# A change to a kernel

A Trainium2 kernel in raw Bass. Each change is traced through the code before it is run; then its result is given, and at the end why.

## The inputs

The reference program's inputs, by name, type and shape:

~~~text
L0_attn_x: float32 [1, 1024, 256]
L0_attn_wq: float32 [256, 256]
L0_attn_wk: float32 [256, 256]
L0_attn_wv: float32 [256, 256]
L0_attn_wo: float32 [256, 256]
L0_ffn_gate_weight: float32 [64, 256]
L0_ffn_w_gate: float32 [64, 256, 96]
L0_ffn_w_up: float32 [64, 256, 96]
L0_ffn_w_down: float32 [64, 96, 256]
~~~

## The kernel

This version passes the check below. Parts that the changes do not touch are left out, as marked.

~~~python
import math
from contextlib import ExitStack
import concourse.bass as bass
from concourse import mybir
F32 = mybir.dt.float32
F32R = mybir.dt.float32r
BF16 = mybir.dt.bfloat16
I32 = mybir.dt.int32
U32 = mybir.dt.uint32
ALU = mybir.AluOpType
ACT = mybir.ActivationFunctionType
AX = mybir.AxisListType
P = 128
N = 1024
D = 256
NT = N // P
DC = D // P
H = 16
DK = D // H
HG = 4
G = H // HG
VW = 32
E = 64
K = 8
I = 96
ROW = 320
EXP, DEST, WGT = D, D + K, D + 2 * K
LROW = D + 3 * K
# ... lines 29 to 33 left out
PAIRS = N * K
# ... lines 35 to 41 left out
NB = 2 * EG
# ... lines 43 to 45 left out
BOUNDED = "the tables are made with first slots clamped to PAIRS and experts to E - 1"
B_BANKS, PV_BANKS, A_BANKS = (0, 1, 2), (3, 4), (5, 6, 7)
T_BANKS, GU_BANKS, DOWN_BANKS, LATE_A_BANKS = (0, 1), (2, 3), (4, 5), (6, 7)
HALF = N // 2
CT = NT // 2
# ... lines 51 to 56 stand in the diff
CHOOSE_STEP, RANK_STEP, WEIGHT_STEP, SCATTER_STEP = 1, 9, 10, 11
SORT_STEP = 12
# ... lines 59 to 65 stand in the diff
HEAD_ROWS = 4 * DK
MAX_ROWS = HEAD_ROWS + 2
SLOTS = 3
def spares_until(q):
    return sum(SPARE_TILES[:max(q, 0)])
# ... lines 71 to 75 left out
def key_tiles(c):
    return list(range((c + 1) * CT))
B_STEPS = [(g, c, kt) for g, c in BLOCKS for kt in key_tiles(c)]
def first_step(m):
    return B_STEPS.index(BLOCKS[m] + (0,))
def last_step(m):
    return first_step(m) + len(key_tiles(BLOCKS[m][1])) - 1
def queries(s):
    g, c, kt = B_STEPS[s]
    return max(kt * P - c * HALF, 0), HALF
def on_diagonal(s):
    g, c, kt = B_STEPS[s]
    return kt >= c * CT
def attention_order():
    stream = []
    for m, (g, c) in enumerate(BLOCKS):
        units = [("max", g, i, j, u) for i in range(c * CT, (c + 1) * CT) for j in range(HG)
                 for u in range(len(a_units(i)))]
        lag = 0 if m == 1 else NEG_LAG
        if m:
            units.insert(lag, ("neg",) + BLOCKS[m - 1])
        stream += units
    stream.append(("neg",) + BLOCKS[-1])
    order, taken = [], 0
    def ahead(count):
        nonlocal taken
        while stream and (taken < count or stream[0][0] == "neg"):
            order.append(stream.pop(0))
            taken += order[-1][0] == "max"
    def others(s):
        here = []
        if CHOOSE_STEP <= s < CHOOSE_STEP + NT:
            here.append(("choose", s - CHOOSE_STEP))
        if s == RANK_STEP:
            here += [("total",), ("ranks",)]
        if s == SORT_STEP:
            here += [("sort", 0), ("sort", 1), ("sorted",)]
        if s == WEIGHT_STEP:
            here.append(("weights",))
        if s in TILE_STEPS:
            n = TILE_STEPS.index(s)
            here.append(("tiles", n) if n < 5 else ("table",))
        here += [("post", m) for m in range(EARLY_BLOCKS - 1) if last_step(m) + LAG + 1 == s]
        here += [("sum", SUM_STEPS.index(s))] if s in SUM_STEPS else []
        here += [("post", EARLY_BLOCKS - 1)] if s == LATE_POST_STEP else []
        here += [("post", EARLY_BLOCKS)] if s == POST_STEP else []
        if OUT_STEP <= s < OUT_STEP + 2:
# ... lines 123 to 128 stand in the diff
            extra = others(s)
            if s < end:
# ... lines 131 to 136 stand in the diff
                    if j % 2 == 1 or s == end - 1:
                        order.extend(extra[:1])
                        extra = extra[1:]
                order.extend(extra)
            else:
                order.append(("pv", s - LAG))
                order.extend(extra)
    middle = first_step(EARLY_BLOCKS)
    late = stream.index(("max", G - 1, 0, 0, 0))
    stream, late_stream = stream[:late], stream[late:]
    stream.append(late_stream.pop(late_stream.index(("neg",) + BLOCKS[EARLY_BLOCKS - 1])))
    steps(0, middle)
    assert not stream
# ... lines 150 to 163 stand in the diff
    order += [("T", "spare", i) for i in range(SPARE_TILES[0])]
    for n in range(E + DOWN_LAG):
        q, j = divmod(n, EG)
        if n < E:
            order.append(("GU", n))
        if n + 2 < E:
            order.append(("T", "tile", n + 2))
        if j == 2:
            order += [("T", "spare", i) for i in range(spares_until(q + 1), spares_until(q + 2))]
        if n < E:
            order.append(("hidden", n))
            order += late_stream[:1]
            late_stream = late_stream[1:]
        if n >= DOWN_LAG:
            order.append(("D", "tile", n - DOWN_LAG))
        if j == 1 and q:
            order += [("D", "spare", i) for i in range(spares_until(q - 1), spares_until(q))]
    assert not late_stream
    order.append(("leftovers",))
    return order
def wait_turn(eng, semaphore, value):
    if not isinstance(value, int) or value > 0:
        eng.wait_ge(semaphore, value)
def build(nc, x, cos, sin, w_in, w_out, w_gu, w_down, out):
    ctx = ExitStack()
    with ctx:
        def sb(name, shape, dt=F32):
            return ctx.enter_context(nc.sbuf_tensor(name, shape, dt))
        def sem(name):
            return ctx.enter_context(nc.semaphore(name))
# ... lines 194 to 196 left out
        qk_parts = dram("qk_parts", [2 * D, 2, N])
        slots = dram("slots", [PAIRS + CAP, ROW])
        y_all = dram("y_all", [PAIRS + (NB + 2) * P, D])
        x_sb = sb("x_sb", [P, NT, D])
        rows = sb("rows", [P, NT, ROW])
        w_out_sb = sb("w_out_sb", [P, DC, D])
        ident = sb("ident", [P, P])
# ... lines 204 to 210 left out
        zero = sb("zero", [P, ROW])
# ... lines 212 to 218 left out
        qz = [sb("qz0", [P, 2, HG, HALF], F32R)]
        kz = [sb("kz0", [P, 2, HG, HALF], F32R)]
        second = ExitStack()
        qz.append(second.enter_context(nc.sbuf_tensor("qz1", [P, 2, HG, HALF], F32R)))
        kz.append(second.enter_context(nc.sbuf_tensor("kz1", [P, 2, HG, HALF], F32R)))
        second.close()
        ring = [sb("tile_bufs", [P, 2 * 2 * HG * HALF])]
        mx = sb("mx", [P, 2, 2, HG, CT])
        mx_low = sb("mx_low", [P, 2, HG, CT])
        neg_hi = sb("neg_hi", [HG * CT, 2, 2, P], F32R)
        neg_lo = sb("neg_lo", [HG * CT, 2, 2, P], F32R)
        probs = sb("probs", [P, P_SLOTS, HG, HALF])
        att_raw = sb("att_raw", [P, 2, HALF])
        rec = sb("rec", [P, 4, HG])
        att = sb("att", [P, NT, D])
# ... lines 234 to 284 left out
        attT = rows[:, :, :].rearrange("p t r -> p (t r)")[:, 0:DC * N].rearrange("p (c n) -> p c n", c=DC)
# ... lines 286 to 296 left out
        is_exp = sb("is_exp", [P, 3, EG + 2, K])
# ... lines 298 to 302 left out
        xg_more = sb("xg_more", [P, 1, LROW])
        front = ExitStack()
        def front_sb(name, shape, dt=F32):
            return front.enter_context(nc.sbuf_tensor(name, shape, dt))
# ... lines 307 to 309 left out
        xnT = front_sb("xnT", [P, DC, N])
# ... lines 311 to 315 left out
        qz.append(third.enter_context(nc.sbuf_tensor("qz2", [P, 2, HG, HALF], F32R)))
        kz.append(third.enter_context(nc.sbuf_tensor("kz2", [P, 2, HG, HALF], F32R)))
        third.close()
        ring.append(sb("tile_bufs_b", [P, 2 * 2 * HG * HALF]))
# ... lines 320 to 322 left out
        def spare_rows(i):
            q, s = SPARES[i]
            return xg_more[:, 0, :] if s else xg[q % RING][:, EG, :]
        def row_loads(q):
            return 16 * sum(EG * (1 + SPARE_TILES[r]) for r in range(q % RING, q + 1, RING))
        def weight_loads(q):
            return 16 * EG * (q // RING + 1)
        y_in = [region(ring[t // EG], t % EG * K * D, K, D) for t in range(NT)]
        ps = ctx.enter_context(nc.psum_tensor("ps", [P, 8, 512], F32))
# ... lines 332 to 338 left out
        s_zero = sem("zeros_ready")
        s_blank = [sem(f"spare_rows_zeroed{b}") for b in range(SLOTS)]
# ... lines 341 to 349 left out
        s_projv = sem("v_projected")
        s_vlog = sem("v_and_logits_out")
        s_rope = sem("rope_products")
        s_rot = sem("qk_rotated")
# ... lines 354 to 360 stand in the diff
        s_mx = sem("maxima_ready")
        s_neg = sem("negmax_ready")
        s_negd = [[sem(f"negmax_placed{b}{c}") for c in range(2)] for b in range(SLOTS)]
        s_bp = sem("scores_made")
        s_be = sem("probs_ready")
        s_pv = sem("pv_done")
        s_acc = sem("att_out")
        s_att = sem("att_normalised")
# ... lines 369 to 390 left out
        s_wr = [sem(f"tile_written{u}") for u in range(NB)]
        s_wrx = [sem(f"spare_written{u}") for u in range(2)]
        s_yl = [sem(f"results_loaded{t}") for t in range(NT)]
        s_sum = sem("results_summed")
# ... lines 395 to 416 stand in the diff
        d_no = {unit: n for n, unit in enumerate(d_order)}
        TILES = len(t_order)
        assert TILES == len(d_order) == E + len(SPARES)
        def of_quad(numbers, q):
            if q < 0:
                return 0
            return 1 + max([numbers["tile", n] for n in range(EG * q, EG * (q + 1))]
                           + [numbers["spare", i] for i in range(spares_until(q), spares_until(q + 1))])
# ... lines 425 to 432 stand in the diff
            xv = x.rearrange("(t p) d -> t p d", p=P)
            w_in_rows = w_in.rearrange("(c p) n -> p c n", p=P)
            for t in range(NT):
                sp.dma_start(x_sb[:, t, :], xv[t]).then_inc(s_x[t], 16)
# ... lines 437 to 439 left out
            sp.dma_start(w_out_sb[:, :, :], w_out.rearrange("(c p) n -> p c n", p=P)).then_inc(s_w, 16)
            def clear_max_rows(b):
                sp.dma_start(qz[b][HEAD_ROWS:MAX_ROWS].bitcast(F32).rearrange("p c h (a n) -> p (c h a) n", n=2 * P),
                             zero[HEAD_ROWS:MAX_ROWS, 0:2 * P].rearrange("p (a n) -> p a n", a=1)
                             .to_broadcast([2, HG * CT, 2 * P])).then_inc(s_clear[b], 16)
            def set_ones(b):
                sp.wait_ge(s_blank[b], 2)
                sp.dma_start(kz[b][HEAD_ROWS:MAX_ROWS].bitcast(F32).rearrange("p c h (a n) -> p (c h a) n", n=P),
                             ones[HEAD_ROWS:MAX_ROWS, :].rearrange("p (a n) -> p a n", a=1)
                             .to_broadcast([2, HG * NT, P])).then_inc(s_clear[b], 16)
# ... lines 450 to 461 stand in the diff
                for r, step, src in ((0, 1, parts), (32, 2, parts[:, 1:2]), (33, 2, parts[:, 0:1])):
                    sp.dma_start(kz[g % SLOTS][r:r // 32 * 32 + 32:step, c, :, :].bitcast(F32),
                                 src.rearrange("(j f) w n -> (f w) j n", j=HG)).then_inc(s_staged[g % SLOTS][c], 16)
            def stage_q(g, c):
                f, n = g * HG * DK, slice(c * HALF, (c + 1) * HALF)
                for r in (0, 32):
                    sp.dma_start(qz[g % SLOTS][r:r + 2 * DK, c, :, :].bitcast(F32),
                                 qk_parts[f:f + HG * DK, :, n].rearrange("(j f) w n -> (f w) j n", j=HG),
# ... lines 470 to 473 left out
            def place_negmax(g, c):
                sp.wait_ge(s_neg, BLOCKS.index((g, c)) + 1)
                sp.wait_ge(s_clear[g % SLOTS], 16 * (1 + g // SLOTS))
                for r, src in ((HEAD_ROWS, neg_hi), (HEAD_ROWS + 1, neg_lo)):
# ... lines 478 to 493 stand in the diff
            stage(2, 0)
            place_negmax(1, 0)
            stage(1, 1)
            stage(2, 1)
            place_negmax(2, 0)
            zero_spare_slots()
            place_negmax(0, 1)
            place_negmax(1, 1)
            sp.wait_ge(s_bp, HG * (last_step(BLOCKS.index((0, 1))) + 1))
# ... lines 503 to 505 left out
            place_negmax(2, 1)
# ... lines 507 to 539 left out
            sp.wait_ge(s_bp, HG * (last_step(BLOCKS.index((1, 1))) + 1))
# ... lines 541 to 543 left out
            sp.wait_ge(s_scat, 16 * NT * K)
            for q in range(2):
                load_rows(q, quad_values(q))
            sp.wait_ge(s_bp, HG * (last_step(BLOCKS.index((2, 1))) + 1))
            for q in range(2, QUADS):
                load_quad(q)
                if q == NEGMAX_QUADS[0]:
                    place_negmax(3, 0)
            place_negmax(3, 1)
# ... lines 553 to 576 left out
            for u in range(NB):
                done = 16 * (E // NB)
                sp.wait_ge(s_wr[u], more * 16 + done if u < EG else done)
            for u in range(2):
                sp.wait_ge(s_wrx[u], 16 * len(SPARES[u::2]))
# ... lines 582 to 588 stand in the diff
        def _(pool):
            chained = [0]
            def link(ins):
                chained[0] += 1
                ins.then_inc(s_pchain, 1)
                pool.wait_ge(s_pchain, chained[0])
            link(pool.memset(ident[:, :], 0.0))
            pool.affine_select(out=ident[:, :], in_=ident[:, :], compare_op=ALU.not_equal, fill=1.0, base=0,
                               pattern=[[-1, P]], channel_multiplier=1).then_inc(s_ident, 1)
            pool.memset(zero[:, :], 0.0).then_inc(s_zero, 1)
            pool.memset(ones[:, :], 1.0).then_inc(s_zero, 1)
            link(pool.memset(minus_half[:, :], -0.5))
            pool.memset(rows[:, :, LROW:ROW], 0.0).then_inc(s_zero, 1)
            for lo, hi in zip(LN_BATCHES, LN_BATCHES[1:]):
# ... lines 603 to 610 stand in the diff
                    pool.affine_select(out=ident_b[:, :], in_=ident_b[:, :], compare_op=ALU.not_equal, fill=1.0, base=0,
                                       pattern=[[-1, P]], channel_multiplier=1).then_inc(s_const, 1)
                    pool.memset(ones_b[:, :], 1.0).then_inc(s_const, 1)
                    pool.memset(zero_b[:, :], 0.0).then_inc(s_const, 1)
# ... lines 615 to 622 left out
                if n == 3:
                    link(pool.memset(mask_qk[:, :], 0.0))
                    pool.affine_select(out=mask_qk[:, :], in_=mask_qk[:, :], compare_op=ALU.is_ge, fill=MASKED,
                                       base=HALF - P, pattern=[[-1, HALF]], channel_multiplier=1).then_inc(s_const, 1)
                if n == 4:
                    pool.iota(rows[:, :, DEST:DEST + K], [[K * P, NT], [1, K]], base=0, channel_multiplier=K,
# ... lines 629 to 636 left out
                if n == 6:
# ... lines 638 to 640 left out
                    wide = EG * sum(n > 0 for n in SPARE_TILES)
# ... lines 642 to 646 left out
            for t in range(NT):
# ... lines 648 to 650 left out
                pool.tensor_tensor(qk_rot[:, t % 2, :], rope_c[:, t % 2, :], rope_s[:, t % 2, :],
                                   ALU.add).then_inc(s_rot, 1)
# ... lines 653 to 655 left out
            for b in range(1, SLOTS):
# ... lines 657 to 659 left out
                for tile in (qz, kz):
                    link(pool.memset(tile[b][HEAD_ROWS:P].bitcast(F32), 0.0))
                    pool.sem_inc(s_blank[b], 1)
# ... lines 663 to 665 left out
            pairs = [(t, k) for t in range(NT) for k in range(K)]
            pool.wait_ge(s_route, 1)
            pool.wait_ge(s_zero, 3)
# ... lines 669 to 692 left out
            def left(s):
                for j in range(EG):
                    pool.wait_ge(s_meta, s + QUADS + 1)
                    pool.wait_ge(s_y, s * EG + TILES + j + 1)
                    pool.sem_inc(s_turn, 1)
                    pool.indirect_dma_start(y_all[:, :], bass.IndirectOffsetOnAxis(ap=dst_left[:, j:j + 1], axis=0),
                                            y_sb[:, j, :], None).then_inc(s_wr[j], 16)
            with pool.If(more >= 1):
                left(0)
                with pool.If(more >= 2):
                    with pool.Fori(1, LEFT_QUADS) as s:
                        with pool.If(s < more):
# ... lines 705 to 715 stand in the diff
                               ps[:, t % 2, 0:DC * P].rearrange("p (c n) -> p c n", n=P), ACT.Copy).then_inc(s_xTe, 1)
            def v_out(t):
                act.wait_ge(s_projv, t + 1)
                act.activation(v_aug[:, t, :, 0:DK], ps[:, t % 2, 0:D].rearrange("p (h c) -> p h c", c=DK), ACT.Copy)
                act.activation(logits[:, t, :], ps[:, t % 2, D:D + E], ACT.Copy).then_inc(s_vlog, 1)
            def hi_out(t):
                act.wait_ge(s_qkT, t + 1)
                act.activation(part_hi[:, :, t * P:(t + 1) * P], ps[:, 6 + t % 2, :].rearrange("p (b n) -> p b n", n=P),
                               ACT.Copy).then_inc(s_hi, 1)
# ... lines 725 to 735 left out
            def exps(s, j):
# ... lines 737 to 741 left out
                act.activation(probs[:, s % P_SLOTS, j, lo:hi], ps[:, B_BANKS[n % len(B_BANKS)], lo:hi],
                               ACT.Exp, scale=DK ** -0.5).then_inc(s_be, 1)
            def att_out(m):
                act.wait_ge(s_pv, last_step(m) + 1)
                if m >= 2:
                    act.wait_ge(s_ap, a_no[("post", m - 2)] + 1)
                act.activation(att_raw[:, m % 2, :], ps[:, PV_BANKS[m % 2], :], ACT.Copy).then_inc(s_acc, 1)
            def blocks(first, end):
                for s in range(first, end + LAG):
# ... lines 751 to 756 left out
                    for m in range(len(BLOCKS)):
# ... lines 758 to 760 left out
            def tanh(n, b, width):
                act.wait_ge(s_gu, n + 1)
                wait_turn(act, s_sg, n - 1)
                act.activation(th[:, b, 0:width], ps[0:I, GU_BANKS[b], 0:width], ACT.Tanh, scale=0.5).then_inc(s_th, 1)
            def result(number, b, y, weight, s_written, written):
                act.wait_ge(s_dn, number + 1)
                wait_turn(act, s_written, 16 * written)
                act.activation(y, ps[:, DOWN_BANKS[b], 0:D], ACT.Copy, scale=weight).then_inc(s_y, 1)
# ... lines 769 to 777 left out
            def rows_out(number, b, n, xT):
                act.wait_ge(s_T, number + 1)
                wait_turn(act, s_gu, n - 3)
                act.activation(xT, ps[:, T_BANKS[b], 0:DC * P].rearrange("p (c n) -> p c n", c=DC),
                               ACT.Copy).then_inc(s_Te, 1)
# ... lines 783 to 786 left out
            def spare_rows_out(i):
# ... lines 788 to 791 left out
                act.activation(xgT[:, q % 2, :, :, P + s * XT:P + (s + 1) * XT],
                               ps[:, T_BANKS[number % 2], 0:DC * P].rearrange("p (c j n) -> p j c n", c=DC, j=EG),
                               ACT.Copy).then_inc(s_Te, 1)
# ... lines 795 to 814 left out
                elif unit[0] == "D" and unit[1] == "tile":
# ... lines 816 to 836 left out
        def _(pe):
            def x_transpose(t):
# ... lines 839 to 841 left out
                for c in range(DC):
                    last = pe.transpose(ps[:, t % 2, c * P:(c + 1) * P], rows[:, t, c * P:(c + 1) * P], ident[:, :])
                last.then_inc(s_xT, 1)
            def project(t):
# ... lines 846 to 848 left out
                for c in range(DC):
                    last = pe.matmul(ps[:, 2 + t % 2, 0:2 * D], xnT[:, c, t * P:(t + 1) * P],
                                     w_in_sb[:, c, 0:2 * D], start=(c == 0), stop=(c == DC - 1))
                last.then_inc(s_proj, 1)
            def project_v(t):
# ... lines 854 to 857 left out
                for c in range(DC):
                    last = pe.matmul(ps[:, t % 2, 0:WIN - 2 * D], xnT[:, c, t * P:(t + 1) * P],
                                     w_in_sb[:, c, 2 * D:WIN], start=(c == 0), stop=(c == DC - 1))
                last.then_inc(s_projv, 1)
            def qk_transpose(t):
# ... lines 863 to 865 left out
                for b in range(4):
                    last = pe.transpose(ps[:, 6 + t % 2, b * P:(b + 1) * P], qk_rot[:, t % 2, b * P:(b + 1) * P],
                                        ident[:, :])
# ... lines 869 to 875 left out
                project(t)
                if t >= 1:
                    qk_transpose(t - 1)
            pe.wait_ge(s_w, 32)
# ... lines 880 to 886 stand in the diff
            def a_free(unit):
                if a_before[a_no[unit]] >= 0:
                    pe.wait_ge(s_ad, a_before[a_no[unit]] + 1)
                return a_bank(unit)
            def max_scores(g, i, j, u):
                lo, width = a_units(i)[u]
                if (i % CT, j, u) == (0, 0, 0):
                    pe.wait_ge(s_staged[g % SLOTS][i // CT], 16 * STAGE_DMAS * (g // SLOTS + 1))
                    pe.wait_ge(s_blank[g % SLOTS], 2)
                    pe.wait_ge(s_clear[g % SLOTS], 16 * (1 + g // SLOTS))
                bank = a_free(("max", g, i, j, u))
                pe.matmul(bank[:, 0:width], head_rows(qz, g, j, i, P), kz[g % SLOTS][0:P, lo // HALF, j, 0:width],
                          start=True, stop=True).then_inc(s_ap, 1)
            def neg_transpose(g, c):
                bank = a_free(("neg", g, c))
                if c == 1:
                    pe.wait_ge(s_mx, g + 1)
                else:
                    pe.wait_ge(s_ad, a_no[("max", g, CT - 1, HG - 1, 0)] + 1)
                pe.transpose(bank[0:HG * CT, 0:P], mx[:, g % 2, c, :, :].rearrange("p h i -> p (h i)"),
                             ident[:, :]).then_inc(s_ap, 1)
            def total():
                bank = a_free(("total",))
                pe.wait_ge(s_chosen, 1)
                for t in range(NT):
                    last = pe.matmul(bank[:, 0:E], ones_b[:, :], chosen[:, t, :], start=(t == 0), stop=(t == NT - 1))
                for t in range(NT):
                    last = pe.matmul(bank[0:E, E:E + 1], chosen[:, t, :], ones_b[:, 0:1], start=(t == 0), stop=(t == NT - 1))
                last.then_inc(s_ap, 1)
            def sorted_columns():
                bank = a_free(("sorted",))
                pe.wait_ge(s_sorted, 1)
                pe.matmul(bank[:, 0:3 * E], ones[0:E, :], by_rank[:, :, :].rearrange("p a b -> p (a b)"),
                          start=True, stop=True).then_inc(s_ap, 1)
            def ranks():
                bank = a_free(("ranks",))
                for t in range(NT):
                    for r in range(t + 1):
                        last = pe.matmul(bank[:, t * E:(t + 1) * E], before_b[:, :] if r == t else ones_b[:, :],
                                         chosen[:, r, :], start=(r == 0), stop=(r == t))
                last.then_inc(s_ap, 1)
            def scores(s, j):
# ... lines 929 to 935 left out
                if n >= len(B_BANKS):
                    pe.wait_ge(s_be, n - len(B_BANKS) + 1)
                bank = ps[:, B_BANKS[n % len(B_BANKS)], :]
                last = pe.matmul(bank[:, lo:hi], head_rows(kz, g, j, kt, P), qz[g % SLOTS][0:P, c, j, lo:hi],
                                 start=True, stop=True, skip_group_check=True)
                if on_diagonal(s):
                    last = pe.matmul(bank[:, lo:lo + P], ident_b[:, :], mask_kq[:, :], start=False, stop=True,
                                     skip_group_check=True)
                last.then_inc(s_bp, 1)
            def pv(s):
                g, c, kt = B_STEPS[s]
                m = BLOCKS.index((g, c))
                lo, hi = queries(s)
                pe.wait_ge(s_be, HG * (s + 1))
                if kt == 0 and m >= 2:
                    pe.wait_ge(s_acc, m - 1)
                for j in range(HG):
                    last = pe.matmul(ps[VW * j:VW * (j + 1), PV_BANKS[m % 2], lo:hi], v_aug[:, kt, g * HG + j, :],
                                     probs[:, s % P_SLOTS, j, lo:hi], start=(kt == 0), stop=True, skip_group_check=True)
                last.then_inc(s_pv, 1)
            def post(m):
                if m == EARLY_BLOCKS - 1:
                    pe.wait_ge(s_y, pe_more * EG + TILES)
                bank = a_free(("post", m))
                pe.wait_ge(s_acc, m + 1)
                for t in range(CT):
                    last = pe.transpose(bank[:, t * P:(t + 1) * P], att_raw[:, m % 2, t * P:(t + 1) * P], ident[:, :])
                last.then_inc(s_ap, 1)
            def spread_columns():
                bank = a_free(("table",))
                pe.wait_ge(s_spread, 1)
                pe.matmul(bank[:, 0:3 * P], ones[:, :], spread[:, :, :].rearrange("p a b -> p (a b)"),
                          start=True, stop=True).then_inc(s_ap, 1)
            def att_transpose(t):
                bank = a_free(("att", t))
                pe.wait_ge(s_att, BLOCKS.index((G - 1, t // CT)) + 1)
                for c in range(DC):
                    last = pe.transpose(bank[:, c * P:(c + 1) * P], att[:, t, c * P:(c + 1) * P], ident[:, :])
                last.then_inc(s_ap, 1)
            def out_project(t):
                bank = a_free(("out", t))
                pe.wait_ge(s_ad, a_no[("att", t)] + 1)
                for c in range(DC):
# ... lines 979 to 984 stand in the diff
                    last = pe.transpose(ps[:, T_BANKS[b], c * P:(c + 1) * P], rows_[:, c * P:(c + 1) * P], ident[:, :])
                last.then_inc(s_T, 1)
            def gate_up(n, b, ready, w_of, xT, width):
                pe.wait_ge(s_Te, ready)
                wait_turn(pe, s_h, n - 1)
                for w in range(2):
                    for c in range(DC):
                        last = pe.matmul(ps[0:I, GU_BANKS[b], w * CAP:w * CAP + width],
# ... lines 993 to 995 left out
            def down(number, n, u, b, w_of):
                pe.wait_ge(s_h, n + 1)
                wait_turn(pe, s_y, number - 1)
                pe.matmul(ps[:, DOWN_BANKS[b], 0:D], hh[:, u, 0:P], w_of[0:I, DC * 2 * I:W_ROW],
# ... lines 1000 to 1011 left out
            def tile_down(kind, n):
                number = d_no[kind, n]
                if number == 0:
                    pe.wait_ge(s_acc, EARLY_BLOCKS)
                    pe.wait_ge(s_ad, early_units)
# ... lines 1017 to 1023 left out
                for j in range(EG):
                    last = pe.matmul(ps[j * XT:(j + 1) * XT, DOWN_BANKS[number % 2], 0:D],
                                     hh[:, (EG * q + j) % NB, P + s * XT:P + (s + 1) * XT],
                                     w_all[q % RING][0:I, j, DC * 2 * I:W_ROW], start=True, stop=True,
                                     skip_group_check=True)
# ... lines 1029 to 1039 left out
            def left(s):
# ... lines 1041 to 1045 left out
                pe.wait_ge(s_wd[b], s * (16 * EG) + weight_loads(QUADS))
                for j in range(EG):
                    gate_up(s * EG + E + j, j % 2, s * EG + TILES + j + 1, w_all[b][:, j, :], xgT[:, 0, j], P)
                    if j:
                        down(s * EG + TILES + j - 1, s * EG + E + j - 1, j - 1, (TILES + j - 1) % 2, w_all[b][:, j - 1, :])
# ... lines 1051 to 1057 stand in the diff
                    pe_more = leftovers()
                if kind in make:
                    make[kind](*what)
        @block.vector
        def _(dve):
            chained = [0]
            def link(ins):
                chained[0] += 1
                ins.then_inc(s_vchain, 1)
                dve.wait_ge(s_vchain, chained[0])
            dve.memset(kz[0][HEAD_ROWS:P].bitcast(F32), 0.0).then_inc(s_blank[0], 1)
            def measure(t):
                dve.wait_ge(s_x[t], 16)
                link(dve.bn_stats(stats[:, t, :], x_sb[:, t, :]))
                link(dve.bn_aggr(moments[:, t, :], stats[:, t, :]))
                dve.tensor_scalar(var_eps[:, t:t + 1], moments[:, t, 1:2], EPS, None, ALU.add).then_inc(s_var, 1)
            def normalise(t):
                dve.wait_ge(s_rstd, sum(t >= border for border in LN_BATCHES))
                dve.tensor_scalar(rows[:, t, 0:D], x_sb[:, t, :], moments[:, t, 0:1], rstd[:, t:t + 1],
                                  ALU.subtract, ALU.mult).then_inc(s_xn, 1)
            def rotate(t):
# ... lines 1079 to 1082 left out
                qk = ps[:, 2 + t % 2, :].rearrange("p (h c) -> p h c", c=DK)
                def table(tab):
                    return tab[:, t, :].rearrange("p (a c) -> p a c", a=1).to_broadcast([P, heads, DK])
                dve.tensor_tensor(rope_c[:, t % 2, :].rearrange("p (h c) -> p h c", c=DK), qk, table(cos_sb),
                                  ALU.mult).then_inc(s_rope, 1)
                for odd in range(2):
                    dve.tensor_tensor(rope_s[:, t % 2, :].rearrange("p (h c) -> p h c", c=DK)[:, :, odd::2],
                                      qk[:, :, 1 - odd::2], table(sin_sb)[:, :, odd::2], ALU.mult).then_inc(s_rope, 1)
            def lo_out(t):
                dve.wait_ge(s_hi, t + 1)
                n = slice(t * P, (t + 1) * P)
                dve.tensor_tensor(part_lo[:, :, n], ps[:, 6 + t % 2, :].rearrange("p (b n) -> p b n", n=P),
# ... lines 1095 to 1128 left out
            def use_total():
                unit = ("total",)
                dve.wait_ge(s_ap, a_no[unit] + 1)
                dve.tensor_copy(cnt_col[:, :], a_bank(unit)[0:E, E:E + 1])
                link(dve.tensor_copy(cnt[:, :], a_bank(unit)[:, 0:E]))
                dve.sem_inc(s_ad, 1)
                link(dve.tensor_tensor_scan(end_e[:, :], ones[:, 0:E], cnt[:, :], 0.0, ALU.mult, ALU.add))
                link(dve.tensor_tensor(base_e[:, :], end_e[:, :], cnt[:, :], ALU.subtract))
            def use_ranks():
                unit = ("ranks",)
                dve.wait_ge(s_ap, a_no[unit] + 1)
# ... lines 1140 to 1142 left out
                dve.sem_inc(s_ad, 1)
# ... lines 1144 to 1147 left out
                dve.tensor_scalar(slot_i[:, :, :], slot_f[:, :, :], -1.0, None, ALU.add).then_inc(s_sloti, 1)
# ... lines 1149 to 1169 left out
            def use_sorted():
                unit = ("sorted",)
                dve.wait_ge(s_ap, a_no[unit] + 1)
                link(dve.tensor_copy(pos[:, :, :], a_bank(unit)[:, 0:3 * E].rearrange("p (a e) -> p a e", a=3)))
                dve.sem_inc(s_ad, 1)
# ... lines 1175 to 1216 left out
            def tile_experts():
                link(dve.tensor_tensor(hot[:, :], is_le[:, 0, :], is_le[:, 1, :], ALU.subtract))
                for a, values in enumerate((exp_pos, shift_e[:, :], end_pos[:, :])):
                    last = dve.tensor_tensor_reduce(junk_e[:, a, :], hot[:, :], values, 1.0, 0.0, ALU.mult, ALU.add,
                                                    col[:, a:a + 1])
                link(last)
            def tile_columns():
                link(dve.scalar_tensor_tensor(col[:, 4:5], part[:, 0:1], float(P), col[:, 1:2], ALU.mult, ALU.add))
                link(dve.tensor_scalar(col[:, 4:5], col[:, 4:5], float(PAIRS), None, ALU.min))
                link(dve.tensor_tensor(col[:, 5:6], col[:, 2:3], col[:, 4:5], ALU.subtract))
                for a, c in enumerate((4, 0, 5)):
                    last = dve.tensor_scalar(spread[:, a, :], ident[:, :], col[:, c:c + 1], None, ALU.mult)
                last.then_inc(s_spread, 1)
            def tables():
                dve.wait_ge(s_ap, a_no[("table",)] + 1)
                bank = a_bank(("table",))
                dve.tensor_copy(left_row[0:1, 0::2], bank[0:1, 0:LEFTS])
                dve.tensor_copy(left_row[0:1, 1::2], bank[0:1, P:P + LEFTS])
                dve.tensor_copy(left_exp[:, :], bank[:, P:P + LEFTS])
                dve.scalar_tensor_tensor(left_out[:, :].rearrange("p (s j) -> p s j", j=EG),
                                         bank[:, 2 * P:2 * P + LEFTS].rearrange("p (s j) -> p s j", j=EG), part[:, 0:1],
                                         trash[:, 0:1, 0:EG].to_broadcast([P, LEFT_QUADS, EG]),
                                         ALU.is_le, ALU.mult).then_inc(s_table, 1)
                dve.wait_ge(s_table, 2)
                dve.sem_inc(s_ad, 1)
            def use_max(g, i, j, u):
                unit = ("max", g, i, j, u)
                lo, width = a_units(i)[u]
                bank = a_bank(unit)[:, 0:width]
                dve.wait_ge(s_ap, a_no[unit] + 1)
                if lo + width == (i + 1) * P:
                    dve.tensor_tensor_reduce(bank, bank, mask_qk[:, HALF - width:HALF], 1.0, TAKEN, ALU.add, ALU.max,
                                             mx[:, g % 2, i // CT, j, i % CT:i % CT + 1]).then_inc(s_ad, 1)
                else:
                    dve.reduce_max(mx_low[:, g % 2, j, i % CT:i % CT + 1], bank, AX.X).then_inc(s_ad, 1)
                if (i, j, u) == (NT - 1, HG - 1, len(a_units(i)) - 1):
                    dve.wait_ge(s_ad, a_no[unit] + 1)
                    dve.tensor_tensor(mx[:, g % 2, 1, :, :], mx[:, g % 2, 1, :, :], mx_low[:, g % 2, :, :],
                                      ALU.max).then_inc(s_mx, 1)
            def use_neg(g, c):
                unit = ("neg", g, c)
                dve.wait_ge(s_ap, a_no[unit] + 1)
                bank = a_bank(unit)[0:HG * CT, 0:P]
                link(dve.tensor_scalar(neg_hi[:, g % 2, c, :], bank, -1.0, None, ALU.mult))
                dve.scalar_tensor_tensor(neg_lo[:, g % 2, c, :], bank, -1.0, neg_hi[:, g % 2, c, :].bitcast(F32),
                                         ALU.mult, ALU.subtract).then_inc(s_neg, 1)
                dve.wait_ge(s_neg, BLOCKS.index((g, c)) + 1)
                dve.sem_inc(s_ad, 1)
            def use_post(m):
                g, q = BLOCKS[m]
                unit = ("post", m)
                dve.wait_ge(s_ap, a_no[unit] + 1)
                bank = a_bank(unit).rearrange("p (t h c) -> p t h c", h=HG, c=VW)
                link(dve.reciprocal(rec[:, :, :].rearrange("p t (h a) -> p t h a", a=1), bank[:, :, :, DK:DK + 1]))
                dve.tensor_tensor(
                    att[:, CT * q:CT * q + CT, g * HG * DK:(g + 1) * HG * DK].rearrange("p t (h c) -> p t h c", c=DK),
                    bank[:, :, :, 0:DK],
                    rec[:, :, :].rearrange("p t (h a) -> p t h a", a=1).to_broadcast([P, CT, HG, DK]),
                    ALU.mult).then_inc(s_att, 1)
                dve.wait_ge(s_att, m + 1)
                dve.sem_inc(s_ad, 1)
            def use_att(t):
                unit = ("att", t)
                if t == 0:
                    dve.wait_ge(s_scat, 16 * NT * K)
                dve.wait_ge(s_ap, a_no[unit] + 1)
                dve.tensor_copy(attT[:, :, t * P:(t + 1) * P],
                                a_bank(unit)[:, 0:DC * P].rearrange("p (c n) -> p c n", c=DC)).then_inc(s_ad, 1)
            def use_out(t):
                unit = ("out", t)
# ... lines 1287 to 1292 stand in the diff
            def chained_meta(ins):
                chain[0] += 1
                ins.then_inc(s_mchain, 1)
            def destinations(rows_of, first, count, exp, k):
                here = slice(first, first + count)
                if k == 0:
                    chained_meta(dve.tensor_tensor(is_exp[:, 0, here, :], rows_of[:, :, EXP:EXP + K],
                                                   exp.rearrange("p (j a) -> p j a", a=1).to_broadcast([P, count, K]),
                                                   ALU.is_equal))
                if k == 1:
                    chained_meta(dve.tensor_tensor(is_exp[:, 1, here, :], is_exp[:, 0, here, :], rows_of[:, :, DEST:DEST + K],
                                                   ALU.mult))
                    chained_meta(dve.tensor_tensor(is_exp[:, 2, here, :], is_exp[:, 0, here, :], rows_of[:, :, WGT:WGT + K],
                                                   ALU.mult))
            def meta(q, k):
# ... lines 1308 to 1311 left out
                if k < 2:
                    near = min(count, EG + 1)
                    destinations(xg[b][:, 0:near, :], 0, near, main_exp[:, q, 0:near], k)
                    if count > near:
                        destinations(xg_more[:, :, :], near, 1, main_exp[:, q, near:count], k)
                if k == 2:
                    if q >= RING:
                        dve.wait_ge(s_y, of_quad(d_no, q - RING))
                    chained_meta(dve.tensor_reduce(dst_f[:, 0:count], is_exp[:, 1, 0:count, :], AX.X, ALU.add))
                    chained_meta(dve.tensor_reduce(w_slot[:, b, 0:count], is_exp[:, 2, 0:count, :], AX.X, ALU.add))
# ... lines 1322 to 1329 left out
            def hidden(n, u, b, last_down, width):
                dve.wait_ge(s_th, n + 1)
                dve.scalar_tensor_tensor(sg[:, b, 0:width], th[:, b, 0:width], 1.0, ps[0:I, GU_BANKS[b], 0:width],
                                         ALU.add, ALU.mult).then_inc(s_sg, 1)
                dve.wait_ge(s_sg, n + 1)
                wait_turn(dve, s_dn, last_down)
                dve.tensor_tensor(hh[:, u, 0:width], sg[:, b, 0:width], ps[0:I, GU_BANKS[b], CAP:CAP + width],
# ... lines 1337 to 1353 left out
            def leftovers():
# ... lines 1355 to 1357 left out
                def left(s):
# ... lines 1359 to 1366 left out
                    chained_meta(dve.tensor_reduce(w_left[:, :], is_exp[:, 2, 0:EG, :], AX.X, ALU.add))
                    chained_meta(dve.tensor_reduce(dst_f[:, 0:EG], is_exp[:, 1, 0:EG, :], AX.X, ALU.add))
# ... lines 1369 to 1375 left out
                with dve.If(more >= 1):
                    left(0)
                    with dve.If(more >= 2):
                        with dve.Fori(1, LEFT_QUADS) as s:
                            with dve.If(s < more):
# ... lines 1381 to 1390 stand in the diff
                    use[kind](*what)
def kernel(**inputs):
    import numpy as np
    import concourse.bacc as bacc
# ... lines 1395 to 1397 left out
    ang = (np.arange(N, dtype=f32)[:, None] * inv).astype(f32)
# ... lines 1399 to 1406 left out
    arrays = {
        "x": a["L0_attn_x"].reshape(N, D), "cos": by_tile(cos), "sin": by_tile(sin), "w_in": w_in,
# ... lines 1409 to 1413 left out
    out = nc.dram_tensor("out", (N, D), F32, kind="ExternalOutput").ap()
    build(nc, *args, out)
    r = run_bass_kernel_spmd(nc, [arrays], core_ids=[0])
    return r.results[0]["out"].reshape(1, N, D)
~~~

## The check

Each version is built for the chip and then run in the instruction-level simulator with its race detector on. The run must end, and the outputs must be finite and agree with the reference within bounds. A version can fail by a data race, a semaphore race, a deadlock, NaN or inf, wrong values, a read of memory that it has not written, or a refusal by the build. The simulator fills memory that was never written with NaN and refuses most reads of bytes that still belong to an earlier tile.

## Change 1, to the kernel above

~~~diff
--- before.py
+++ after.py
@@ -51,6 +51,7 @@
 BLOCKS = ((0, 0), (1, 0), (2, 0), (0, 1), (1, 1), (2, 1), (3, 0), (3, 1))
 AHEAD = 24
 NEG_LAG = 2
+EARLY_V = 4
 LAG = 2
 DOWN_LAG = 2
 P_SLOTS = 4
@@ -59,7 +60,7 @@
 SCATTER_UNITS = 84
 TILE_STEPS = (16, 18, 20, 21, 22, 24)
 EARLY_BLOCKS = 6
-SUM_STEPS = (38, 39, 41, 43, 45, 46, 47)
+SUM_STEPS = (40, 42, 43, 45, 46, 47, 48, 49)
 NEGMAX_QUADS = (10,)
 LATE_POST_STEP, POST_STEP, OUT_STEP = 38, 43, 45
 STAGE_DMAS = 5
@@ -123,6 +124,10 @@
             here += [("att", t) for t in range(2 * (s - OUT_STEP), 2 * (s - OUT_STEP) + 2)]
         if OUT_STEP < s <= OUT_STEP + 2:
             here += [("out", t) for t in range(2 * (s - OUT_STEP - 1), 2 * (s - OUT_STEP - 1) + 2)]
+        if s == OUT_STEP + 2:
+            here.append(("att_first",))
+        if s == OUT_STEP + 4:
+            here += [("pre", t) for t in range(CT, NT)]
         return here
     def steps(first, end):
         for s in range(first, end + LAG):
@@ -131,6 +136,9 @@
                 for j in range(HG):
                     n = s * HG + j
                     ahead(AHEAD + n + min(max(n - 32, 0) // 1, 16))
+                    if n == 0:
+                        for t in range(EARLY_V, NT):
+                            order.insert(3 * (t - EARLY_V) + 2, ("v", t))
                     order.append(("b", s, j))
                     if j == 1 and s >= first + LAG:
                         order.append(("pv", s - LAG))
@@ -150,14 +158,7 @@
     order += expert_order(late_stream)
     steps(middle, len(B_STEPS))
     m = len(BLOCKS) - 1
-    order.append(("post", m))
-    for t in range(CT, NT):
-        order.append(("att", t))
-        if t == CT:
-            order += [("sum", u) for u in range(len(SUM_STEPS), NT)]
-        else:
-            order.append(("out", t - 1))
-    order.append(("out", NT - 1))
+    order += [("post", m), ("att_second",)] + [("last", t) for t in range(CT, NT)]
     return order
 def expert_order(late_stream):
     order = [("begin",), ("T", "tile", 0), ("T", "tile", 1)]
@@ -354,7 +355,7 @@
         s_qkT = sem("qk_transposed")
         s_hi = sem("hi_ready")
         s_lo = sem("lo_ready")
-        s_parts = [sem(f"parts_stored{b}") for b in range(2)]
+        s_parts = [sem(f"parts_stored{n}") for n in ("_of_first_group", "", "_of_second_half")]
         s_staged = [[sem(f"heads_staged{b}{c}") for c in range(2)] for b in range(SLOTS)]
         s_ap = sem("a_unit_made")
         s_ad = sem("a_unit_used")
@@ -395,22 +396,28 @@
         s_xy = sem("residual_added")
         s_sorted = sem("ranks_spread")
         s_turn = sem("tile_may_be_written")
+        s_last = sem("last_tiles_projected")
+        s_added = sem("last_tiles_added")
         s_out = sem("stored")
         CONSTS = 14
         order = attention_order()
-        a_order = [unit for unit in order if unit[0] in ("max", "neg", "total", "ranks", "sorted", "table", "post", "att", "out")]
+        a_order = [unit for unit in order if unit[0] in ("max", "neg", "total", "ranks", "sorted", "table", "post", "att", "out",
+                                                         "att_first", "att_second")]
         a_no = {unit: n for n, unit in enumerate(a_order)}
         first_expert, last_expert = order.index(("begin",)), order.index(("leftovers",))
         early_units = sum(unit in a_no for unit in order[:first_expert])
         late_units = early_units + sum(unit in a_no for unit in order[first_expert:last_expert])
+        fixed = {("post", len(BLOCKS) - 1): B_BANKS[0], ("att_second",): B_BANKS[1]}
         a_banks, a_before, a_last = [], [], {}
         for n in range(len(a_order)):
             banks = LATE_A_BANKS if early_units <= n < late_units else A_BANKS
-            a_banks.append(banks[n % len(banks)])
+            a_banks.append(fixed.get(a_order[n], banks[n % len(banks)]))
             a_before.append(a_last.get(a_banks[n], -1))
             a_last[a_banks[n]] = n
         def a_bank(unit):
             return ps[:, a_banks[a_no[unit]], :]
+        out_banks = [a_banks[a_no["out", t]] for t in (CT - 2, CT - 1)]
+        out_banks += [B_BANKS[2], PV_BANKS[0]]
         t_order = [unit[1:] for unit in order if unit[0] == "T"]
         d_order = [unit[1:] for unit in order if unit[0] == "D"]
         t_no = {unit: n for n, unit in enumerate(t_order)}
@@ -425,8 +432,9 @@
         def head_rows(tile, g, j, tile_no, rows_):
             c, t = divmod(tile_no, CT)
             return tile[g % SLOTS][0:rows_, c, j, t * P:(t + 1) * P]
-        def y_sum(t):
-            return y_in[t - 1][:, 0, :] if t else xg_more[:, 0, 0:D]
+        assert [a_no["att_first",] - a_no["out", t] for t in (CT - 2, CT - 1)] == [2, 1]
+        def last_out(t):
+            return ps[:, out_banks[t - CT], 0:D]
         block = ctx.enter_context(nc.Block())
         @block.sync
         def _(sp):
@@ -450,12 +458,12 @@
             def zero_spare_slots():
                 for r in range(0, CAP, XT):
                     sp.dma_start(slots[PAIRS + r:PAIRS + r + XT, :], zero[0:XT, :]).then_inc(s_zeroed, 16)
-            def store_parts(c):
+            def store_parts(c, p0, p1, b0, step, done):
                 n = slice(c * HALF, (c + 1) * HALF)
                 for w, (tile, ready) in enumerate(((part_hi, s_hi), (part_lo, s_lo))):
                     sp.wait_ge(ready, (c + 1) * CT)
-                    sp.dma_start(qk_parts[:, w, n].rearrange("(b p) n -> p b n", p=P),
-                                 tile[:, :, n].bitcast(F32)).then_inc(s_parts[c], 16)
+                    sp.dma_start(qk_parts[:, w, n].rearrange("(b p) n -> p b n", p=P)[p0:p1, b0::step],
+                                 tile[p0:p1, b0::step, n].bitcast(F32)).then_inc(done, 16)
             def stage_k(g, c):
                 f, n = D + g * HG * DK, slice(c * HALF, (c + 1) * HALF)
                 parts = qk_parts[f:f + HG * DK, :, n]
@@ -478,16 +486,19 @@
                     sp.dma_start(qz[g % SLOTS][r:r + 1, c, :, :].bitcast(F32).rearrange("o h (i q) -> o (h i) q", q=P),
                                  src[:, g % 2, c, :].bitcast(F32)).then_inc(s_negd[g % SLOTS][c], 16)
             sp.wait_ge(s_zero, 2)
-            store_parts(0)
+            store_parts(0, 0, HEAD_ROWS, 0, 2, s_parts[0])
             sp.wait_ge(s_parts[0], 32)
             stage(0, 0)
             set_ones(0)
+            store_parts(0, HEAD_ROWS, P, 0, 2, s_parts[1])
+            store_parts(0, 0, P, 1, 2, s_parts[1])
+            sp.wait_ge(s_parts[1], 64)
             stage(1, 0)
+            store_parts(1, 0, P, 0, 1, s_parts[2])
             set_ones(1)
-            store_parts(1)
-            sp.wait_ge(s_parts[1], 32)
+            place_negmax(0, 0)
+            sp.wait_ge(s_parts[2], 32)
             stage(0, 1)
-            place_negmax(0, 0)
             sp.wait_ge(s_vlog, NT)
             sp.wait_ge(s_rot, NT)
             set_ones(2)
@@ -582,7 +593,10 @@
             for t in range(NT):
                 sp.dma_start(y_in[t], y_all[0:PAIRS, :].rearrange("(t p k) d -> t p k d", p=P, k=K)[t]).then_inc(s_yl[t], 16)
             for t in range(NT):
-                sp.wait_ge(s_ad, a_no[("out", t)] + 1)
+                if t < CT:
+                    sp.wait_ge(s_ad, a_no[("out", t)] + 1)
+                else:
+                    sp.wait_ge(s_added, t - CT + 1)
                 sp.dma_start(out.rearrange("(t p) d -> t p d", p=P)[t], x_sb[:, t, :]).then_inc(s_out, 16)
             sp.wait_ge(s_out, 16 * NT)
         @block.gpsimd
@@ -603,8 +617,6 @@
                 pool.wait_ge(s_var, hi)
                 pool.tensor_tensor(rstd[:, lo:hi], var_eps[:, lo:hi], minus_half[:, lo:hi], ALU.pow).then_inc(s_rstd, 1)
             pool.wait_ge(s_rstd, len(LN_BATCHES) - 1)
-            link(pool.memset(qz[0][HEAD_ROWS:P].bitcast(F32), 0.0))
-            pool.sem_inc(s_blank[0], 1)
             def constants(n):
                 if n == 0:
                     link(pool.memset(ident_b[:, :], 0.0))
@@ -705,11 +717,15 @@
                             left(s)
             for t in range(NT):
                 pool.wait_ge(s_sum, t + 1)
-                pool.tensor_tensor(x_sb[:, t, :], x_sb[:, t, :], y_sum(t), ALU.add).then_inc(s_xy, 1)
+                pool.tensor_tensor(x_sb[:, t, :], x_sb[:, t, :], y_in[t][:, 0, :], ALU.add).then_inc(s_xy, 1)
         @block.scalar
         def _(act):
             act.dma_start(cos_sb[:, :, :], cos).then_inc(s_rope_tab, 16)
             act.dma_start(sin_sb[:, :, :], sin).then_inc(s_rope_tab, 16)
+            act.wait_ge(s_zero, 1)
+            act.activation(qz[0][HEAD_ROWS:P].rearrange("p c h n -> p (c h n)"),
+                           zero[HEAD_ROWS:P, 0:1].to_broadcast([P - HEAD_ROWS, 2 * HG * HALF]),
+                           ACT.Copy).then_inc(s_blank[0], 1)
             def xT_out(t):
                 act.wait_ge(s_xT, t + 1)
                 act.activation(xnT[:, :, t * P:(t + 1) * P],
@@ -880,7 +896,7 @@
             project_v(0)
             project_v(1)
             qk_transpose(NT - 1)
-            for t in range(2, NT):
+            for t in range(2, EARLY_V):
                 project_v(t)
             pe.wait_ge(s_const, CONSTS)
             pe.wait_ge(s_lo, NT)
@@ -979,6 +995,27 @@
                     last = pe.matmul(bank[:, 0:D], attT[:, c, t * P:(t + 1) * P], w_out_sb[:, c, :],
                                      start=(c == 0), stop=(c == DC - 1))
                 last.then_inc(s_ap, 1)
+            def att_transpose_first():
+                bank = a_free(("att_first",))
+                for t in range(CT, NT):
+                    last = pe.transpose(bank[:, (t - CT) * P:(t - CT + 1) * P], att[:, t, 0:P], ident[:, :])
+                last.then_inc(s_ap, 1)
+            def project_first(t):
+                if t == CT:
+                    pe.wait_ge(s_ad, a_no[("att_first",)] + 1)
+                    pe.wait_ge(s_acc, len(BLOCKS) - 1)
+                pe.matmul(last_out(t), attT[:, 0, t * P:(t + 1) * P], w_out_sb[:, 0, :], start=True, stop=False,
+                          skip_group_check=True)
+            def att_transpose_second():
+                bank = a_free(("att_second",))
+                pe.wait_ge(s_att, len(BLOCKS))
+                for t in range(CT, NT):
+                    last = pe.transpose(bank[:, (t - CT) * P:(t - CT + 1) * P], att[:, t, P:2 * P], ident[:, :])
+                last.then_inc(s_ap, 1)
+            def project_second(t):
+                pe.wait_ge(s_ad, a_no[("att_second",)] + 1)
+                pe.matmul(last_out(t), attT[:, 1, t * P:(t + 1) * P], w_out_sb[:, 1, :], start=False, stop=True,
+                          skip_group_check=True).then_inc(s_last, 1)
             def transpose_rows(number, b, rows_):
                 wait_turn(pe, s_Te, number - 1)
                 for c in range(DC):
@@ -1051,7 +1088,8 @@
                 j = EG - 1
                 down(s * EG + TILES + j, s * EG + E + j, j, (TILES + j) % 2, w_all[b][:, j, :])
             make = {"max": max_scores, "neg": neg_transpose, "total": total, "ranks": ranks, "post": post,
-                    "table": spread_columns, "att": att_transpose, "out": out_project, "b": scores, "pv": pv,
+                    "table": spread_columns, "att": att_transpose, "out": out_project, "att_first": att_transpose_first,
+                    "pre": project_first, "att_second": att_transpose_second, "last": project_second, "b": scores, "pv": pv, "v": project_v,
                     "sorted": sorted_columns, "T": tile_transpose, "GU": tile_gate_up, "D": tile_down}
             for kind, *what in order:
                 if kind == "leftovers":
@@ -1287,6 +1325,14 @@
                 dve.wait_ge(s_ap, a_no[unit] + 1)
                 dve.wait_ge(s_xy, t + 1)
                 dve.tensor_tensor(x_sb[:, t, :], a_bank(unit)[:, 0:D], x_sb[:, t, :], ALU.add).then_inc(s_ad, 1)
+            def use_att_half(c):
+                unit = ("att_second",) if c else ("att_first",)
+                dve.wait_ge(s_ap, a_no[unit] + 1)
+                dve.tensor_copy(attT[:, c, HALF:N], a_bank(unit)).then_inc(s_ad, 1)
+            def add_last(t):
+                dve.wait_ge(s_last, t - CT + 1)
+                dve.wait_ge(s_xy, t + 1)
+                dve.tensor_tensor(x_sb[:, t, :], last_out(t), x_sb[:, t, :], ALU.add).then_inc(s_added, 1)
             def tiles(n):
                 (main_tables, tile_counts, tile_ranges, tile_experts, tile_columns)[n]()
             chain = [0]
@@ -1381,10 +1427,12 @@
                                 left(s)
             def add_results(t):
                 dve.wait_ge(s_yl[t], 16)
-                wait_turn(dve, s_sum, t)
-                dve.tensor_reduce(y_sum(t), y_in[t].rearrange("p k d -> p d k"), AX.X, ALU.add).then_inc(s_sum, 1)
+                for half in (K // 2, K // 4):
+                    link(dve.tensor_tensor(y_in[t][:, 0:half, :], y_in[t][:, 0:half, :], y_in[t][:, half:2 * half, :], ALU.add))
+                dve.tensor_tensor(y_in[t][:, 0, :], y_in[t][:, 0, :], y_in[t][:, 1, :], ALU.add).then_inc(s_sum, 1)
             use = {"choose": choose, "total": use_total, "ranks": use_ranks, "weights": weights, "tiles": tiles,
-                   "att": use_att, "out": use_out, "table": tables, "max": use_max, "neg": use_neg, "post": use_post,
+                   "att": use_att, "out": use_out, "att_first": lambda: use_att_half(0),
+                   "att_second": lambda: use_att_half(1), "last": add_last, "table": tables, "max": use_max, "neg": use_neg, "post": use_post,
                    "hidden": tile_hidden, "leftovers": leftovers, "sum": add_results, "sort": sort, "sorted": use_sorted}
             for kind, *what in order:
                 if kind in use:
~~~

### Trace

1. Diff, hunk by hunk.
- `EARLY_V = 4`.
- `SUM_STEPS` grows from 7 to 8 entries, up to step 49.
- `others` gains `att_first` (step 47) and `pre` (step 49).
- `("v", t)` units are inserted at n == 0.
- The tail becomes `post`, `att_second` and four `last`.
- `s_parts` has three semaphores. `s_last` and `s_added` are new.
- `fixed` puts post 7 in bank 0 and att_second in bank 1. `out_banks` is new.
- `y_sum` goes.
- `store_parts` is split by partition and block. `place_negmax(0, 0)` moves ahead of `stage(0, 1)`.
- Output stores 4..7 wait on `s_added`.
- The zeroing of `qz[0]` moves from Pool to Scalar.
- PE projects only v 0..3 before the constants wait.
- The new PE and Vector functions arrive, and a tree of adds replaces `tensor_reduce`.

2. The v insertions. After `ahead(24)` the order starts with 16 max units of (0,0), then neg(0,0). Inserts at 3*(t-4)+2 give indices 2, 5, 8, 11, all among the g=0 max units. `project_v` writes banks 0 and 1 while max uses 5, 6, 7. n == 0 occurs once, since the second `steps` starts at s=36. Only PE has "v" in its table; `a_order` filters it out. All four stand before `("b", 0, 0)`.

3. Can v 4..7 deadlock? PE now passes `s_const >= 14`, `s_lo >= 8` and the waits of max(0,0,0,0): `s_staged[0][0]`, `s_blank[0] >= 2`, `s_clear[0] >= 16`. SP reaches those through `store_parts(0,...)`, `stage(0, 0)` and `set_ones(0)`, none needing `s_vlog`. SP's `wait_ge(s_vlog, NT)` comes later. Slot 2's Pool memset presumably waits on the v work, but slot 1 is earlier in that loop and g=1 maxima follow all v units. Whether any of the 14 `s_const` increments lies in Pool lines 653 to 665, behind such a wait, is left out; the printed increments sit in `constants(n)`, before it. No printed cycle.

4. Does score 0 overwrite bank 0 while `v_out(6)` reads it? `scores` waits in lines 929 to 935, left out. `project_v(7)` was no nearer a guard before, and neither `place_negmax(0, 0)` nor any max unit ahead of score 0 implies `s_vlog`, in either version. The needed wait is therefore unseen, and the change does not touch it.

5. `qz[0]` rows 64..127. Scalar waits `s_zero >= 1`; Pool's first `s_zero` increment belongs to `memset(zero)`. Input is [64, 1] broadcast to [64, 4096], output 2*4*512 = 4096 elements, FP32R. Both operands start at partition 64, and Scalar may write SBUF. `s_blank[0]` gets one from Vector and one from Scalar, and every reader waits for 2. SP writes rows 64..65 only after `s_clear[0]`, which follows `s_blank[0] >= 2`. The removed Pool `link` keeps its Python count consistent, and it did not feed `s_const`.

6. The part stores. `[p0:p1, b0::step]` with (0, 64, 0, 2) covers blocks 0 and 2, partitions 0..63: q rows 0..63 and k rows 256..319, exactly group 0. Two DMAs give 32. Then partitions 64..127 of blocks 0 and 2, and all of blocks 1 and 3: four DMAs, 64, waited in full. `stage(1, 0)` reads rows 64..127 and 320..383, now stored. Half 1 is stored on `s_parts[2]` and waited at 32 before `stage(0, 1)`. Each wait is for the full total, as the Trainium skill's page "DMA: Bandwidth & Descriptors" demands. The outstanding stores touch other rows or columns than the staging reads.
Does anything else read `s_parts`? Pool lines 657 to 659 are left out, so this stays open but is not evidence of a fault.

7. `place_negmax(0, 0)` earlier: it needs neg(0,0), which needs 16 maxima from stage(0,0) and four v units, none needing `stage(0, 1)`. No cycle.

8. Steps at the end. There are 4*4 + 4*8 = 48 score steps; middle = 36, and s runs to 49. A units from L: post5 L0, post6 L1, att0..3 L2..L5, out0..3 L6..L9, att_first L10, post7 L11, att_second L12. The assertion wants [2, 1]: 10-8 and 10-9, satisfied. Sums fall at 40, 42, 43, 45, 46, 47, 48, 49. out0 at 46 needs `s_xy` 1, and out3 at 47 needs 4, with five sums already placed by 46. `last` needs 8, with sum 7 at step 49. No Vector wait points at a later sum.

9. att_first reads `att[:, 4..7, 0:128]`, groups 0 and 1, written by posts 3 and 4. Its `a_free` waits `s_ad` of L7, and `use_post` increments `s_ad` only after its `s_att` wait. Closed. The copy fills `attT[:, 0, 512:1024]` from a [128, 512] bank; the scatters out of the rows buffer are covered by the `s_scat` wait in `use_att(0)`, earlier on Vector.

10. `pre` banks. t=4 and t=5 use the banks of out2 and out3; `s_ad >= a_no[att_first]+1` implies Vector has read both. t=6 uses bank 2, last read by exp number 191 (191 % 3 = 2); PE's earlier `pv(47)` waited `s_be >= 192`. t=7 uses bank 3, block 6's accumulator, freed by `s_acc >= 7`. Block 7 stays in bank 4.

11. Do the pending sums survive? Between `start=True, stop=False` and the second matmul, PE writes bank 0 (post7) and bank 1 (att_second). The PSUM page says `first_mm` clears only the written bank, so the four banks keep their bits and the second matmul adds. Banks 0 and 1 were freed by the same `s_be` wait, so a_before = -1 is harmless.

12. att_second waits `s_att >= 8` and reads features 128..255, from blocks 5 and 7. The copy precedes `project_second` through `s_ad`. `s_last` counts 1..4 in PE order. Vector reads one bank while PE writes another. `s_added` gates output stores 4..7, after `s_xy` gates x_sb.

13. The tree: [0:4]+=[4:8], [0:2]+=[2:4], [0]+=[1]. `link` waits after each of the first two, so the same-engine read-after-write is covered. Pool reads `y_in[t][:, 0, :]` after `s_sum`. The dropped `wait_turn(s_sum, t)` guarded writes into `y_in[t-1]`, which no longer occur. In-place operands coincide exactly. Rounding differs only slightly.

14. Names: `att_first` and `att_second` carry empty arguments and the lambdas take none; `pre` is absent from Vector's table and skipped there. All shapes agree.

15. Weighing. Nothing printed fails. The riskiest new access is `project_first` into banks 2 and 3 and two A banks, closed by `pv(47)`'s `s_be` wait and the `s_ad` and `s_acc` waits. The remaining risk is in unseen Pool waits (`s_const`, `s_parts`). The forecast is a pass.

Verdict before the run: it passes the check (chance of passing: 80 in 100).

### Result

The version passed the check. It also gave the right result on a Trainium2 chip.

## Why change 1 passed

A near version failed with a data race:

~~~text
PsumBankConflict: PSUM bank conflict (core 0): DVE READ(ps) and the earlier PE WRITE(ps) both use PSUM bank 6, partitions 0-31, and nothing orders them: the earlier instruction is PE instruction #1410 and engine DVE is only synchronized with PE instructions through #1409.
Prior Instruction I-6897 :  PE Matmult wait:S[a_unit_used]>=222 out=[dt.float32@ps_set+3328:[[4096, 128], [1, 256]]] in=[dt.float32@w_out_sb_set+256:[[512, 128], [1, 256]], dt.float32@rows_set+1664:[[2560, 128], [1, 128]]] start_tensor_calc=False stop_tensor_calc=True tile_size=(128, 128) tile_position=(0, 0)  update:S[last_tiles_projected]++1
[cut]
~~~

From that version to this one:

~~~diff
--- before.py
+++ after.py
@@ -127,5 +127,5 @@
         if s == OUT_STEP + 2:
             here.append(("att_first",))
-        if s == OUT_STEP + 3:
+        if s == OUT_STEP + 4:
             here += [("pre", t) for t in range(CT, NT)]
         return here
@@ -418,4 +418,5 @@
             return ps[:, a_banks[a_no[unit]], :]
         out_banks = [a_banks[a_no["out", t]] for t in (CT - 2, CT - 1)]
+        out_banks += [B_BANKS[2], PV_BANKS[0]]
         t_order = [unit[1:] for unit in order if unit[0] == "T"]
         d_order = [unit[1:] for unit in order if unit[0] == "D"]
@@ -434,5 +435,5 @@
         assert [a_no["att_first",] - a_no["out", t] for t in (CT - 2, CT - 1)] == [2, 1]
         def last_out(t):
-            return ps[:, out_banks[(t - CT) // 2], (t - CT) % 2 * D:((t - CT) % 2 + 1) * D]
+            return ps[:, out_banks[t - CT], 0:D]
         block = ctx.enter_context(nc.Block())
         @block.sync
@@ -1001,5 +1002,7 @@
                 last.then_inc(s_ap, 1)
             def project_first(t):
-                pe.wait_ge(s_ad, a_no[("att_first",)] + 1)
+                if t == CT:
+                    pe.wait_ge(s_ad, a_no[("att_first",)] + 1)
+                    pe.wait_ge(s_acc, len(BLOCKS) - 1)
                 pe.matmul(last_out(t), attT[:, 0, t * P:(t + 1) * P], w_out_sb[:, 0, :], start=True, stop=False,
                           skip_group_check=True)
~~~

The easiest place to break was the tail, where Vector's `add_last` overlaps PE's `project_second`. `s_last` rises after each matmul, so Vector may read tile 4 while PE writes tile 5. `return ps[:, out_banks[t - CT], 0:D]`, with `out_banks += [B_BANKS[2], PV_BANKS[0]]`, keeps this right: the wait `>=222` makes `att_second` unit 221, so out2 and out3 are units 217 and 218, and tiles 4..7 get banks 6, 7, 2 and 3.

The near version put two tiles in each bank. Its message names a PE write at `ps_set+3328`, which is 6*512 + 256, the second half of bank 6. The input `rows_set+1664` is 1024 + 640, chunk 1 of tile 5. Vector is ordered only through #1409, likely `project_second(4)`. The read is therefore likely `add_last(4)` on the first half. Disjoint columns do not help: the rule, in the message and the PSUM page, is bank × quadrant, and the page says the chip reports an error and colliding reads mostly get wrong data.

The layout carried a second fault, which no run shows. Tile 5's `start=True` would clear tile 4's bits, so tile 4's second matmul would overwrite its partial sum. By the page this gives wrong sums on the chip. One bank per tile removes both.

The trace in hindsight. Step 12 decided it: "Vector reads one bank while PE writes another". Step 11 adds that no later `start=True` touches a bank holding a pending sum, so the passing version lacks the near version's second fault too.

Step 5 holds for `qz[0]`, its subject: `place_negmax` writes rows 64 and 65 there only after `s_clear[0]`, which `set_ones(0)` raises after `s_blank[0]` reaches 2.

Step 3 guessed at slot 2's Pool wait; steps 3, 4 and 6 left doubts on lines not printed. The pass settles, for this build, that no deadlock follows, that bank 0 is guarded at score 0, and that the `s_parts` waits agree.

To carry over. When PE finishes output tiles one by one while Vector drains them, check that the tile being read and the tile being written lie in different PSUM banks, not merely different columns. For sums left open, check also that no other group's `start=True` falls in the same bank and quadrant before they close.
